# A change to a kernel

A Trainium2 kernel in raw Bass. Each change is traced through the code before it is run; then its result is given, and at the end why.

## The inputs

From the reference program:

~~~python
kernel_name = 'mk_decoder_postln_d1_seqx_r4_0be323'
~~~

The reference program's inputs, by name, type and shape:

~~~text
x: float32 [16, 256, 256]
ctx_1024: float32 [16, 256, 256]
L0_attn_A: float32 [256]
L0_attn_B: float32 [256, 256]
L0_attn_W: float32 [256, 256]
L0_attn_b: float32 [256]
L0_xattn_Wq: float32 [256, 256]
L0_xattn_bq: float32 [256]
L0_xattn_Wk: float32 [256, 256]
L0_xattn_bk: float32 [256]
L0_xattn_Wv: float32 [256, 256]
L0_xattn_bv: float32 [256]
L0_xattn_Wo: float32 [256, 256]
L0_xattn_bo: float32 [256]
L0_ffn_router_w1: float32 [256, 128]
L0_ffn_router_w2: float32 [128, 16]
L0_ffn_w1: float32 [16, 256, 512]
L0_ffn_w2: float32 [16, 256, 512]
L0_ffn_w3: float32 [16, 512, 256]
~~~

## The kernel

This version passes the check below. Parts that the changes do not touch are left out, as marked.

~~~python
from contextlib import ExitStack
import concourse.bass as bass
from concourse import mybir
F32 = mybir.dt.float32
F32R = mybir.dt.float32r
U32 = mybir.dt.uint32
BF16 = mybir.dt.bfloat16
ALU = mybir.AluOpType
ACT = mybir.ActivationFunctionType
AX = mybir.AxisListType
P = 128
NB = 16
S = 256
D = 256
KT = D // P
TT = S // P
NH = 16
DH = D // NH
HG = 4
NG = NH // HG
# ... lines 21 to 27 stand in the diff
FF = 512
FT = FF // P
NC2 = NB // 2
EPS = 1e-5
MASKED = -4e9
BIG = 3e38
class Iter:
# ... lines 35 to 38 left out
    def lin(self, a, c):
        return self.j * (self.unit * a) + (a * self.r + c)
    def pairs(self, a, d):
        return self.j * (self.unit // 2 * a) + a * ((self.r + d) // 2 + 1)
    def batch(self, d):
        return not self.fixed or 0 <= self.i + d < NB
    def at_least(self, n):
        return not self.fixed or self.i >= n
def counts(value):
    return not isinstance(value, int) or value > 0
# ... lines 49 to 52 left out
def refine_deviation(pool, met, var, guess, tmp, rstd, chain, before, ready):
    met()
    pool.tensor_scalar(rstd, var, EPS, None, ALU.add)
    pool.tensor_tensor(tmp, guess, guess, ALU.mult).then_inc(chain, 1)
    pool.wait_ge(chain, before + 1)
    pool.tensor_tensor(tmp, tmp, rstd, ALU.mult).then_inc(chain, 1)
    pool.wait_ge(chain, before + 2)
    met()
    pool.tensor_scalar(tmp, tmp, -0.5, 1.5, ALU.mult, ALU.add).then_inc(chain, 1)
    pool.wait_ge(chain, before + 3)
    pool.tensor_tensor(rstd, guess, tmp, ALU.mult).then_inc(ready, 1)
def mixing(nc, dram, keep):
    with ExitStack() as ctx:
        def sb(name, *shape, dt=F32):
            return ctx.enter_context(nc.sbuf_tensor(name, [P, *shape], dt))
        def ps(name):
            return ctx.enter_context(nc.psum_tensor(name, [P, 512], F32))
        def sem(name):
            return ctx.enter_context(nc.semaphore(name))
# ... lines 72 to 75 left out
        wo = sb("wo", NG, D)
        rw1 = sb("rw1", KT, HID)
        cos, sin = sb("cos", S), sb("sin", S)
# ... lines 79 to 84 left out
        xin = [sb(f"xin{n}", TT, D) for n in range(2)]
        state = sb("state", KT, S)
        xb = sb("xb", TT, D)
        pre = {n: sb(f"pre_{n}", TT, D) for n in "YO"}
        stats, mv, rstd = ({n: sb(f"{name}_{n}", TT, *rest) for n in "YO"}
                           for name, rest in (("stats", (6,)), ("mv", (2,)), ("rstd", ())))
        log, guess, newton = ({n: sb(f"{name}_{n}", TT) for n in "YO"} for name in ("log", "guess", "newton"))
        x1 = [sb(f"x1_{n}", TT, D) for n in range(4)]
# ... lines 93 to 99 stand in the diff
        q_stack = [sb(f"q_stack{n}", 2, NH // 2, S, dt=F32R) for n in range(2)]
        k_stack = [sb(f"k_stack{n}", NH // 2, S, dt=F32R) for n in range(2)]
        vp = [sb(f"vp{n}", TT, NH, 2 * DH) for n in range(2)]
        scored = [sb(f"scored{n}", TT, SPAN) for n in range(2)]
        nmax = [sb(f"nmax{n}", 32) for n in range(NG)]
        nmaxT = [sb(f"nmaxT{n}", P, dt=F32R) for n in range(2)]
        probsT = [sb(f"probsT{n}", HG, 2, SPAN) for n in range(2)]
# ... lines 107 to 110 left out
        attnT = [sb(f"attnT{n}", NG, S) for n in range(2)]
# ... lines 112 to 116 left out
        attn = [ps(f"attn{n}") for n in range(2)]
        dve_met, pool_met, sp_met = sem("dve_met"), sem("pool_met"), sem("sp_met")
        const_in = {n: sem(f"const_{n}") for n in ("wb", "ww", "wq", "wk", "wv", "wo", "rw1", "rope", "band", "ident",
                                                   "columns", "b_mix", "bv")}
        wo_zeroed, bf_ready = sem("wo_zeroed"), sem("bf_ready")
# ... lines 122 to 128 stand in the diff
        ln_chain, log_chain, guess_ready, newton_chain, rstd_ready = (
            {n: sem(f"{name}_{n}") for n in "YO"}
            for name in ("ln_chain", "log_chain", "guess_ready", "newton_chain", "rstd_ready"))
        x1_ready, x2_ready, x2_kept = sem("x1_ready"), sem("x2_ready"), sem("x2_kept")
        rope_chain = sem("rope_chain")
        rot_chain, rot_ready, turned, high_ready, low_ready, stacked = (
# ... lines 135 to 141 stand in the diff
        inverse_chain, inverse_ready = sem("inverse_chain"), sem("inverse_ready")
        weight = lambda name: dram[name].rearrange("(k p) n -> p k n", p=P)
        wo_rows = dram["WoT"].rearrange("(g q d) n -> q d g n", g=NG, q=HG)
        FIXED = 4 + 2 + NG
        PARTS = (("high", "high", "low"), ("high", "low", "high"))
        STACK_DMAS = 2 * 3
        block = ctx.enter_context(nc.Block())
        DELAY = {"U": -2, "Y": -2, "X": -1, "K": -1, "Q": -1, "V": -1, "O": 2, "OX": 2, "R": 2}
        def uses(it, name, before=0):
            return it.lin(1, 1 - DELAY[name] - before)
        def there(it, name):
            return it.batch(-DELAY[name])
        def bank(name):
            return work[0 if name in ORDER[0] else 1]
        def earlier(it, name):
            names = ORDER[0] if name in ORDER[0] else ORDER[1]
# ... lines 158 to 162 left out
            return None, 0
        def group(t, lag):
            return (t - lag) // HG
        def has(it, n):
            return it.batch(0) if n >= 0 else it.batch(-1)
# ... lines 168 to 175 stand in the diff
            load_x(0, 0)
            sp.dma_start(ww[:], weight("mix_WT")).then_inc(const_in["ww"], 16)
            load_c(0, 0)
            sp.dma_start(wk[:], weight("WkT")).then_inc(const_in["wk"], 16)
            sp.dma_start(cos[:], dram["cos"]).then_inc(const_in["rope"], 16)
            sp.dma_start(sin[:], dram["sin"]).then_inc(const_in["rope"], 16)
            sp.dma_start(wq[:], weight("WqT")).then_inc(const_in["wq"], 16)
            load_x(1, 1)
            sp.dma_start(wv[:], weight("WvT")).then_inc(const_in["wv"], 16)
            sp.wait_ge(wo_zeroed, 1)
            for q in range(HG):
                sp.dma_start(wo[32 * q:32 * q + DH, :, :], wo_rows[q]).then_inc(const_in["wo"], 16)
            sp.dma_start(wo[DH:DH + 1, 0, :], dram["bo"].partition_broadcast(1)).then_inc(const_in["wo"], 16)
            sp.dma_start(rw1[:], weight("rw1")).then_inc(const_in["rw1"], 16)
            sp.wait_ge(fixed_set, FIXED)
            def met():
                sp.sem_inc(sp_met, 1)
            def maxima(it, g):
                if has(it, g):
                    sp.wait_ge(nmax_kept, it.lin(NG, g + 1))
                    met()
                    par = (it.r + (g < 0)) % 2
# ... lines 198 to 221 stand in the diff
                        met()
                        sp.wait_ge(xb_ready, it.lin(1, 1))
# ... lines 224 to 242 stand in the diff
                for r in (2, 3, 4, 5):
                    step(Iter(j, r, 4))
            for i in (14, 15, 16, 17):
                step(Iter(0, i, 4))
            sp.wait_ge(x2_kept, 16 * NB + 1)
        @block.gpsimd
        def _(pool):
            nc.gpsimd.memset(wo[:], 0.0).then_inc(wo_zeroed, 1)
            for n in range(2):
# ... lines 252 to 264 stand in the diff
                                        ALU.subtract).then_inc(low_ready[which], 1)
            def inverse_deviation(it, n):
                pool.wait_ge(guess_ready[n], uses(it, n))
                refine_deviation(pool, met, mv[n][:, :, 1], guess[n][:], newton[n][:], rstd[n][:],
                                 newton_chain[n], it.lin(3, -3 * DELAY[n]), rstd_ready[n])
            def inverse_sums(it, g):
                b = g % 2
                pool.wait_ge(rough_ready, it.lin(NG, g + 1))
                nc.gpsimd.tensor_tensor(inverse[b][:], sums[b][:], rough[b][:], ALU.mult).then_inc(inverse_chain, 1)
                pool.wait_ge(inverse_chain, it.lin(2 * NG, 2 * g + 1))
                met()
                nc.gpsimd.tensor_scalar(inverse[b][:], inverse[b][:], -1.0, 2.0, ALU.mult, ALU.add).then_inc(inverse_chain, 1)
                pool.wait_ge(inverse_chain, it.lin(2 * NG, 2 * g + 2))
                nc.gpsimd.tensor_tensor(inverse[b][:], inverse[b][:], rough[b][:], ALU.mult).then_inc(inverse_ready, 1)
            def step(it):
# ... lines 280 to 300 stand in the diff
                    if not it.at_least(-1):
                        pool.wait_ge(const_in["b_mix"], 16)
                    else:
# ... lines 304 to 309 stand in the diff
                    inverse_sums(it, -1)
            for i in (-2, -1, 0, 1):
                step(Iter(0, i, 4))
            with pool.Fori(0, 3) as j:
# ... lines 314 to 318 left out
        def _(pe):
            def first_use(it, name, const, n=1):
                if it.fixed and it.i == DELAY[name]:
                    pe.wait_ge(const_in[const], 16 * n)
            def begin(it, name):
                other, before = earlier(it, name)
                if other is not None:
                    pe.wait_ge(freed[other], uses(it, other, before) + FREED_EARLY.get(other, 0))
                return bank(name)
            def heads(it, t):
                if it.batch(0):
                    par = it.r % 2
                    if counts(it.lin(NH, t - 1)):
                        pe.wait_ge(scored_ready, it.lin(NH, t - 1))
                    if t == 0:
                        for s in stacked:
                            pe.wait_ge(s, it.lin(16 * STACK_DMAS, 16 * STACK_DMAS))
                    for q in range(TT):
                        mm = nc.tensor.matmul(score[t % 2][:, q * SPAN:(q + 1) * SPAN],
                                              q_stack[par][0:TOP, t % 2, t // 2, q * P:(q + 1) * P],
                                              k_stack[par][0:TOP, t // 2, q * FIRST:q * FIRST + SPAN], start=True, stop=True)
                    mm.then_inc(score_ready, 1)
            def turn_maxima(it, t):
                g = group(t, 5)
                if has(it, g):
                    pe.wait_ge(scored_ready, it.lin(NH, HG * (g + 1)))
                    if counts(it.lin(NG, g - 3)):
                        pe.wait_ge(attnT_ready, it.lin(NG, g - 3))
                    nc.tensor.transpose(attn[g % 2][0:32, S:S + P], nmax[g % NG][:], ident[:]).then_inc(nmax_turned, 1)
            def turned_heads(it, t):
                u = t - LAG
                if has(it, u):
                    par = (it.r + (u < 0)) % 2
                    g, v = u // HG, u % NH
# ... lines 353 to 359 stand in the diff
                                     start=True, stop=False)
                    nc.tensor.matmul(out, k_stack[par][0:TOP + 1, f, k * P:(k + 1) * P],
# ... lines 362 to 368 stand in the diff
                    pe.wait_ge(freed["V"], it.lin(1, 1 if g >= 0 else 0))
                    if has(it, g + 2):
                        pe.wait_ge(nmax_kept, it.lin(NG, g + 3))
                    else:
                        pe.wait_ge(attnT_ready, it.lin(NG, g - 1))
                    for k in range(TT):
                        for q in range(HG):
                            mm = nc.tensor.matmul(attn[g % 2][32 * q:32 * q + 32, k * FIRST:k * FIRST + SPAN],
                                                  vp[vpar][:, k, HG * (g % NG) + q, :],
# ... lines 378 to 380 left out
            def project(it, name, w, x, turned_x=False):
                out = begin(it, name)
                for n in range(TT):
                    for k in range(KT):
                        cols = slice(n * P, (n + 1) * P)
# ... lines 386 to 394 left out
            def step(it):
                fill = it.fixed and it.i == -1
                for t in range(NH):
                    heads(it, t)
# ... lines 399 to 405 stand in the diff
                        pe.wait_ge(c_in[(it.r + 1) % 2], it.pairs(16, 1))
                        project(it, "K", wk, cT[(it.r + 1) % 2])
                    if t == 0 and there(it, "X"):
                        first_use(it, "X", "ident")
                        pe.wait_ge(x1_ready, it.lin(1, 2))
                        transposed(it, "X", x1[(it.r + 1) % 4])
                    if t == 3 and there(it, "Q"):
# ... lines 413 to 420 stand in the diff
                        for g in range(NG):
                            mm = nc.tensor.matmul(bank("O")[:, n * D:(n + 1) * D], attnT[it.r % 2][:, g, n * P:(n + 1) * P],
# ... lines 423 to 440 stand in the diff
                        pe.wait_ge(freed["OX"], uses(it, "OX") + FREED_EARLY["OX"])
                        w = begin(it, "R")
                        for k in range(KT):
                            mm = nc.tensor.matmul(w[:, 0:S], rw1[:, k, :], x2T[:, k, :],
                                                  start=(k == 0), stop=(k == KT - 1))
                        mm.then_inc(ready["R"], 1)
            for i in (-2, -1):
                step(Iter(0, i, 4))
            pe.wait_ge(bf_ready, 2)
            for i in (0, 1):
# ... lines 451 to 457 stand in the diff
                    step(Iter(j, r, 4))
            for i in (14, 15, 16, 17):
                step(Iter(0, i, 4))
        @block.scalar
        def _(act):
            act.dma_start(acol[:], dram["mix_A"]).then_inc(const_in["columns"], 16)
            act.dma_start(bq[:], dram["bq"]).then_inc(const_in["columns"], 16)
            act.dma_start(bk[:], dram["bk"]).then_inc(const_in["columns"], 16)
            act.dma_start(b_mix[:], dram["mix_b"].partition_broadcast(P)).then_inc(const_in["b_mix"], 16)
            act.dma_start(ident[:], dram["ident"]).then_inc(const_in["ident"], 16)
            act.dma_start(band[:], dram["band"].rearrange("(t p) k -> p t k", p=P)).then_inc(const_in["band"], 16)
            act.dma_start(bv[:], dram["bv"].partition_broadcast(P)).then_inc(const_in["bv"], 16)
            act.wait_ge(const_in["columns"], 48)
            act.sem_inc(x2_kept, 1)
            for name, n in FREED_EARLY.items():
                act.sem_inc(freed[name], n)
            act.preload_act_table_set("natural_log_exp_and_others")
            def exponentials(it, t):
                u = t - LAG
                if has(it, u):
                    g = u // HG
                    act.wait_ge(scoreT_ready, it.lin(NH, u + 1))
                    if counts(it.lin(NG, g - 1)):
                        act.wait_ge(attn_ready, it.lin(NG, g - 1))
                    nc.scalar.activation(probsT[g % 2][:, u % HG, :, :].rearrange("p a s -> p (a s)"),
# ... lines 483 to 496 stand in the diff
                    act.wait_ge(sums_log_ready, it.lin(NG, g + 1))
                    nc.scalar.activation(rough[g % 2][:], sums_log[:], ACT.Exp, scale=-1.0).then_inc(rough_ready, 1)
            def estimate(it, n):
                act.wait_ge(ln_chain[n], it.lin(2, 2 - 2 * DELAY[n]))
                estimate_deviation(act, mv[n][:, :, 1], log[n][:], guess[n][:], log_chain[n], it.lin(1, -DELAY[n]), guess_ready[n])
            def biased(it, which):
                name, bias = "KQ"[which], (bk, bq)[which]
                act.wait_ge(ready[name], uses(it, name))
                if it.at_least(0):
                    act.wait_ge(low_ready[which], it.lin(1, 1))
                for k in range(KT):
                    a = nc.scalar.activation(raw[which][:, k, :], bank(name)[:, k * S:(k + 1) * S],
                                             ACT.Identity, bias=bias[:, k:k + 1])
                a.then_inc(freed[name], 1)
            def heighten(it, which):
                act.wait_ge(turned[which], it.lin(1, 2))
                if it.at_least(0):
                    act.wait_ge(stacked[which], it.lin(16 * STACK_DMAS, 16 * STACK_DMAS))
                nc.scalar.copy(high[which][:], raw[which][:]).then_inc(high_ready[which], 1)
            def columns(it, name, out):
                act.wait_ge(ready[name], uses(it, name))
                nc.scalar.copy(out[:].rearrange("p k s -> p (k s)"), bank(name)[:]).then_inc(freed[name], 1)
# ... lines 519 to 544 stand in the diff
                        nc.scalar.copy(r1[:, bass.ds(it.lin(S, -2 * S), S)], bank("R")[:, 0:S]).then_inc(freed["R"], 1)
            for i in (-2, -1, 0, 1):
                step(Iter(0, i, 4))
            with act.Fori(0, 3) as j:
                for r in (2, 3, 4, 5):
# ... lines 550 to 553 left out
        def _(dve):
            for n in range(2):
                nc.vector.memset(vp[n][:], 1.0).then_inc(fixed_set, 1)
                nc.vector.memset(k_stack[n][TOP:P].bitcast(F32), 1.0).then_inc(fixed_set, 1)
            for n in range(NG):
                nc.vector.memset(nmax[n][:], 0.0).then_inc(fixed_set, 1)
            dve.wait_ge(const_in["columns"], 48)
            def met():
                dve.sem_inc(dve_met, 1)
            turn = [d ^ 4 for d in range(32)]
            sums_from = [DH + d % DH for d in range(32)]
            def maxima(it, t):
                if it.batch(0):
                    g = t // HG
                    if it.fixed and it.i == 0 and t == 0:
                        dve.wait_ge(fixed_set, FIXED)
                    dve.wait_ge(score_ready, it.lin(NH, t + 1))
                    if t % HG == 0 and it.at_least(1):
                        dve.wait_ge(nmax_turned, it.lin(NG, g - 3))
                    met()
                    for q in range(TT):
                        col = HG * (t % 2) + 2 * (t // 2 % 2) + q
                        op = nc.vector.tensor_tensor_reduce(
                            scored[t % 2][:, q, :], score[t % 2][:, q * SPAN:(q + 1) * SPAN], band[:, q, :],
                            -1.0, BIG, ALU.add, ALU.min, nmax[g][:, col:col + 1])
                    op.then_inc(scored_ready, 1)
            def statistics(it, n, added):
                dve.wait_ge(ready[n], uses(it, n))
                nc.vector.tensor_tensor(pre[n][:].rearrange("p t d -> p (t d)"), bank(n)[:],
                                        added[:].rearrange("p t d -> p (t d)"), ALU.add).then_inc(freed[n], 1)
                dve.wait_ge(freed[n], uses(it, n))
# ... lines 585 to 588 left out
                met()
# ... lines 590 to 592 left out
            def normalise(it, n, out, done):
                dve.wait_ge(rstd_ready[n], uses(it, n))
                for t in range(TT):
                    op = nc.vector.tensor_scalar(out[:, t, :], pre[n][:, t, :], mv[n][:, t, 0:1], rstd[n][:, t:t + 1],
                                                 ALU.subtract, ALU.mult)
                op.then_inc(done, 1)
            def rotated(it, which):
                dve.wait_ge(freed["KQ"[which]], uses(it, "KQ"[which]))
                met()
                nc.vector.stream_shuffle(rot[which][:].rearrange("p k s -> p (k s)"),
                                         raw[which][:].rearrange("p k s -> p (k s)"), turn).then_inc(rot_chain[which], 1)
                dve.wait_ge(rot_chain[which], it.lin(1, 2))
                if not which and not it.at_least(0):
                    dve.wait_ge(const_in["rope"], 32)
                nc.vector.tensor_tensor(rot[which][:], rot[which][:], sin[:].unsqueeze(1).to_broadcast([P, KT, S]),
                                        ALU.mult).then_inc(rot_ready[which], 1)
# ... lines 609 to 621 stand in the diff
                    if t == 3 and there(it, "K"):
# ... lines 623 to 640 stand in the diff
                        for const in ("ident", "band"):
# ... lines 642 to 648 stand in the diff
                        if not it.at_least(0):
                            dve.wait_ge(const_in["bv"], 16)
                            dve.wait_ge(fixed_set, FIXED)
                        for k in range(TT):
                            op = nc.vector.tensor_tensor(vp[(it.r + 1) % 2][:, k, :, 0:DH],
# ... lines 654 to 660 stand in the diff
            with dve.Fori(0, 3) as j:
                for r in (2, 3, 4, 5):
                    step(Iter(j, r, 4))
            for i in (14, 15, 16, 17):
                step(Iter(0, i, 4))
def routing(nc, dram, keep):
    G = NB * NE // P
    GB = NB // G
    with ExitStack() as ctx:
        def sb(name, *shape, dt=F32):
            return ctx.enter_context(nc.sbuf_tensor(name, [P, *shape], dt))
        def sem(name):
            return ctx.enter_context(nc.semaphore(name))
# ... lines 674 to 686 left out
        turned = [ctx.enter_context(nc.psum_tensor(f"turnedr{n}", [P, 512], F32)) for n in range(2 * G)]
        rw2_in, zeroed, placed, silu_done = sem("rw2_in"), sem("zeroed"), sem("placed"), sem("silu_done")
        logits_ready, nmax_ready, exp_done = sem("logits_ready"), sem("nmax_ready"), sem("exp_done")
        chain, picked, rows_turned = sem("chain"), sem("picked"), sem("rows_turned")
        acc_set = sem("acc_set")
        block = ctx.enter_context(nc.Block())
        @block.sync
        def _(sp):
            sp.dma_start(rw2[:], dram["rw2"]).then_inc(rw2_in, 16)
            sp.dma_start(row_base[:], dram["row_base"]).then_inc(rw2_in, 16)
            sp.dma_start(slot_base[:], dram["slot_base"]).then_inc(rw2_in, 16)
            for c in range(NC2):
                sp.dma_start(dram["acc"][c], dram["x2"][c * 2 * S:(c + 1) * 2 * S, :]).then_inc(acc_set, 16)
# ... lines 700 to 718 left out
        def _(pe):
# ... lines 720 to 728 left out
            for g in range(G):
                for n, src in enumerate((token, weight)):
                    nc.tensor.transpose(turned[2 * g + n][:, 0:P], src[g][:].rearrange("p a s -> p (a s)"),
                                        ident[:]).then_inc(rows_turned, 1)
        @block.vector
        def _(dve):
# ... lines 735 to 743 left out
            nc.vector.tensor_scalar(nmax[:], nmax[:], -1.0, None, ALU.mult).then_inc(nmax_ready, 1)
# ... lines 745 to 782 left out
def experts(nc, dram, keep):
    CB = NC2 // 2
    W = CB * P
    with ExitStack() as ctx:
        def sb(name, *shape, dt=F32):
            return ctx.enter_context(nc.sbuf_tensor(name, [P, *shape], dt))
        def ps(name):
            return ctx.enter_context(nc.psum_tensor(name, [P, 512], F32))
        def sem(name):
            return ctx.enter_context(nc.semaphore(name))
        ident, row_of, slot_of, weight_of = keep["ident"], keep["row_of"], keep["slot_of"], keep["weight_of"]
        SHAPES = ((KT, FF), (KT, FF), (FT, D))
        raw = [sb(f"raw{n}", *shape) for n, shape in enumerate(SHAPES)]
# ... lines 796 to 799 left out
        rows = sb("rows", NC2, D)
# ... lines 801 to 815 left out
        raw_in, w_hi_ready, w_lo_ready = sem("raw_in"), sem("w_hi_ready"), sem("w_lo_ready")
        rows_taken, slots_taken, pool_met = sem("rows_taken"), sem("slots_taken"), sem("pool_met3")
        rows_in = [sem(f"rows_in{n}") for n in range(2)]
        rows_turned, xT_hi_ready, xT_lo_ready = sem("rows_turned3"), sem("xT_hi_ready"), sem("xT_lo_ready")
        product_ready, gate_ready, hidden_ready = sem("product_ready"), sem("gate_ready"), sem("hidden_ready")
        h_hi_ready, h_lo_ready = sem("h_hi_ready"), sem("h_lo_ready")
        y_ready, y_scaled = sem("y_ready"), sem("y_scaled")
        added = [sem(f"added{c}") for c in range(NC2)]
        last_in = [sem(f"last_in{c}") for c in range(NC2)]
        log_chain, guess_ready, newton_chain = sem("log_chain3"), sem("guess_ready3"), sem("newton_chain3")
        ln, rstd_ready, ln_done, out_done = sem("ln"), sem("rstd_ready3"), sem("ln_done"), sem("out_done")
# ... lines 827 to 836 left out
        def _(sp):
            def load(it):
                if it.at_least(1):
                    sp.wait_ge(w_lo_ready, it.lin(3, 0))
                for n, name in enumerate(("w1", "w2", "w3")):
                    src = dram[name][bass.ds(it.i, 1)].rearrange("o (k p) f -> p (o k) f", p=P)
                    sp.dma_start(raw[n][:], src).then_inc(raw_in, 16)
            all_experts(sp, load)
            for c in range(NC2):
                sp.wait_ge(added[c], 16 * NE)
                sp.dma_start(last[:, c, :, :], dram["acc"][c].rearrange("(t p) d -> p t d", p=P)).then_inc(last_in[c], 16)
# ... lines 848 to 853 left out
        def _(pool):
            def gather(it, h):
                par = it.r % 2
# ... lines 857 to 859 left out
                for m in range(CB):
                    c = CB * h + m
                    nc.gpsimd.indirect_dma_start(
                        rows[:, c, :], None, dram["x2"],
                        bass.IndirectOffsetOnAxis(ap=rows_now[par][:, c:c + 1], axis=0)).then_inc(rows_in[h], 16)
# ... lines 865 to 869 left out
            def scatter(it, h):
                for m in range(CB):
# ... lines 872 to 876 left out
                    nc.gpsimd.indirect_dma_start(
                        dram["acc"][c], bass.IndirectOffsetOnAxis(ap=slots_now[it.r % 2][:, c:c + 1], axis=0),
                        y[m][:], None, compute_op=ALU.add).then_inc(added[c], 16)
# ... lines 880 to 903 left out
        def _(pe):
# ... lines 905 to 920 left out
            def up(it, h):
                par = it.r % 2
# ... lines 923 to 934 left out
            def down(it, h):
                par = it.r % 2
# ... lines 937 to 959 left out
        def _(act):
            def split_weights(it):
                par = it.r % 2
# ... lines 963 to 965 left out
                for n in range(3):
                    nc.scalar.copy(w_hi[par][n][:], raw[n][:]).then_inc(w_hi_ready, 1)
# ... lines 968 to 1018 left out
        def _(dve):
            def split_weights(it):
                par = it.r % 2
                for n in range(3):
                    dve.wait_ge(w_hi_ready, it.lin(3, n + 1))
                    nc.vector.tensor_tensor(w_lo[par][n][:], raw[n][:], w_hi[par][n][:], ALU.subtract).then_inc(w_lo_ready, 1)
# ... lines 1025 to 1033 left out
            def multiply(it, h):
                for f in range(FT):
# ... lines 1036 to 1038 left out
                    nc.vector.tensor_tensor(hidden[f % 2][:], gate[f % 2][:], value_bank[f % 2][:],
                                            ALU.mult).then_inc(hidden_ready, 1)
# ... lines 1041 to 1073 left out
def program(nc, dram):
    with ExitStack() as ctx:
        def sb(name, *shape):
            return ctx.enter_context(nc.sbuf_tensor(name, [P, *shape], F32))
# ... lines 1078 to 1086 left out
def kernel(**inputs):
# ... lines 1088 to 1104 left out
    rows = np.arange(P)
# ... lines 1106 to 1117 left out
    dram = {k: nc.dram_tensor(f"in_{k}", v.shape, F32, kind="ExternalInput").ap() for k, v in arrays.items()}
    dram["x2"] = nc.dram_tensor("x2_rows", (NB * S, D), F32, kind="Internal").ap()
    dram["acc"] = [nc.dram_tensor(f"acc_rows{c}", (2 * S, D), F32, kind="Internal").ap() for c in range(NC2)]
    dram["out"] = nc.dram_tensor("out_0", (NB, S, D), F32, kind="ExternalOutput").ap()
# ... lines 1122 to 1124 left out
~~~

## The check

Each version is built for the chip and then run in the instruction-level simulator with its race detector on. The run must end, and the outputs must be finite and agree with the reference within bounds. A version can fail by a data race, a semaphore race, a deadlock, NaN or inf, wrong values, a read of memory that it has not written, or a refusal by the build. The simulator fills memory that was never written with NaN and refuses most reads of bytes that still belong to an earlier tile.

## Change 1, to the kernel above

~~~diff
--- before.py
+++ after.py
@@ -21,7 +21,7 @@
 WINDOW = 50
 SPAN = P + WINDOW
 FIRST = P - WINDOW
-LAG = 10
+LAG = 9
 HID = 128
 NE = 16
 CAP = 64
@@ -93,7 +93,7 @@
         x1T = sb("x1T", KT, S)
         raw = [sb("raw_k", KT, S), sb("raw_q", KT, S)]
         rot = [sb("rot_k", KT, S), sb("rot_q", KT, S)]
-        rope = sb("rope", KT, S)
+        rope = [sb("rope_k", KT, S), sb("rope_q", KT, S)]
         high, low = ([sb(f"{name}_{x}", KT, S, dt=F32R) for x in "kq"] for name in ("high", "low"))
         STACK = 3 * DH
         TOP = 2 * STACK
@@ -122,7 +122,7 @@
         x_in = [sem(f"x_in{n}") for n in range(2)]
         c_in = [sem(f"c_in{n}") for n in range(2)]
         fixed_set = sem("fixed_set")
-        ORDER = (("X", "Q", "U", "OX"), ("K", "O", "Y", "V", "R"))
+        ORDER = (("X", "Q", "U", "Y", "OX"), ("K", "O", "V", "R"))
         ready, freed = ({n: sem(f"{what}_{n}") for names in ORDER for n in names} for what in ("ready", "freed"))
         FREED_EARLY = {"OX": 1, "R": 1}
         xb_ready = sem("xb_ready")
@@ -135,7 +135,8 @@
             [sem(f"{name}_{x}") for x in "kq"]
             for name in ("rot_chain", "rot_ready", "turned", "high_ready", "low_ready", "stacked"))
         score_ready, scored_ready = sem("score_ready"), sem("scored_ready")
-        nmax_turned, nmax_kept, nmax_in = sem("nmax_turned"), sem("nmax_kept"), sem("nmax_in")
+        nmax_turned, nmax_kept = sem("nmax_turned"), sem("nmax_kept")
+        nmax_in = [sem(f"nmax_in{n}") for n in range(2)]
         scoreT_ready, probs_ready = sem("scoreT_ready"), sem("probs_ready")
         attn_ready, attnT_ready = sem("attn_ready"), sem("attnT_ready")
         sums_ready, sums_log_ready, rough_ready = sem("sums_ready"), sem("sums_log_ready"), sem("rough_ready")
@@ -168,8 +169,8 @@
         @block.sync
         def _(sp):
             def load_x(par, b):
+                sp.dma_start(xin[par][:], dram["x"][b].rearrange("(t p) d -> p t d", p=P)).then_inc(x_in[par], 16)
                 sp.dma_start(xT[par][:], dram["xT"][b].rearrange("(k p) s -> p k s", p=P)).then_inc(x_in[par], 16)
-                sp.dma_start(xin[par][:], dram["x"][b].rearrange("(t p) d -> p t d", p=P)).then_inc(x_in[par], 16)
             def load_c(par, b):
                 sp.dma_start(cT[par][:], dram["cT"][b].rearrange("(k p) s -> p k s", p=P)).then_inc(c_in[par], 16)
             sp.dma_start(wb[:], weight("mix_BT")).then_inc(const_in["wb"], 16)
@@ -198,24 +199,21 @@
                     f = 2 * (g % NG)
                     for a in range(2):
                         sp.dma_start(q_stack[par][TOP:TOP + 1, a, f:f + 2, :].bitcast(F32),
-                                     nmaxT[g % 2][HG * a:HG * a + HG, :].bitcast(F32)).then_inc(nmax_in, 16)
-            def stack(it, which):
+                                     nmaxT[g % 2][HG * a:HG * a + HG, :].bitcast(F32)).then_inc(nmax_in[g % 2], 16)
+            def stack(it, which, kind):
+                part, landed = (high, high_ready) if kind == "high" else (low, low_ready)
                 par = (it.r + 1) % 2
-                if it.at_least(1):
-                    sp.wait_ge(scoreT_ready, it.lin(NH, 0))
-                for kind, part, landed in (("high", high, high_ready), ("low", low, low_ready)):
-                    sp.wait_ge(landed[which], it.lin(1, 2))
-                    met()
-                    for c in range(3):
-                        if PARTS[which][c] == kind:
-                            for a in range(2):
-                                rows = slice(STACK * a + DH * c, STACK * a + DH * c + DH)
-                                dst = q_stack[par][rows, a] if which else k_stack[par][rows]
-                                src = part[which][64 * a:64 * a + 64].rearrange("p f s -> p (f s)")
-                                sp.dma_start(dst.rearrange("d (k f) s -> d k (f s)", f=KT).bitcast(F32),
-                                             src.bitcast(F32)).then_inc(stacked[which], 16)
+                sp.wait_ge(landed[which], it.lin(1, 2))
+                met()
+                for c in range(3):
+                    if PARTS[which][c] == kind:
+                        for a in range(2):
+                            rows = slice(STACK * a + DH * c, STACK * a + DH * c + DH)
+                            dst = q_stack[par][rows, a] if which else k_stack[par][rows]
+                            src = part[which][64 * a:64 * a + 64].rearrange("p f s -> p (f s)")
+                            sp.dma_start(dst.rearrange("d (k f) s -> d k (f s)", f=KT).bitcast(F32),
+                                         src.bitcast(F32)).then_inc(stacked[which], 16)
             def step(it):
-                maxima(it, -1)
                 if it.batch(2):
                     if it.at_least(0):
                         sp.wait_ge(ready["V"], uses(it, "V", 1))
@@ -224,19 +222,24 @@
                         met()
                         load_x(it.r % 2, it.lin(1, 2))
                     load_c(it.r % 2, it.lin(1, 2))
+                maxima(it, -1)
                 maxima(it, 0)
                 if there(it, "K"):
-                    stack(it, 0)
+                    if it.at_least(1):
+                        sp.wait_ge(scoreT_ready, it.lin(NH, 0))
+                    stack(it, 0, "high")
                 maxima(it, 1)
                 if there(it, "Q"):
-                    stack(it, 1)
+                    stack(it, 0, "low")
+                    stack(it, 1, "high")
+                    stack(it, 1, "low")
+                maxima(it, 2)
                 if there(it, "O"):
                     sp.wait_ge(x2_ready, it.lin(1, -1))
                     sp.wait_ge(ready["OX"], uses(it, "OX"))
                     met()
                     sp.dma_start(dram["x2"][bass.ds(it.lin(S, -2 * S), S), :].rearrange("(t p) d -> p t d", p=P),
                                  x2cur[:]).then_inc(x2_kept, 16)
-                maxima(it, 2)
             for i in (-1, 0, 1):
                 step(Iter(0, i, 4))
             with sp.Fori(0, 3) as j:
@@ -252,13 +255,14 @@
                 nc.gpsimd.memset(q_stack[n][:].bitcast(F32), 0.0).then_inc(fixed_set, 1)
             def met():
                 pool.sem_inc(pool_met, 1)
+            def cosine(it, which):
+                pool.wait_ge(freed["KQ"[which]], uses(it, "KQ"[which]))
+                nc.gpsimd.tensor_tensor(rope[which][:], raw[which][:], cos[:].unsqueeze(1).to_broadcast([P, KT, S]),
+                                        ALU.mult).then_inc(rope_chain, 1)
             def rotate(it, which):
-                pool.wait_ge(freed["KQ"[which]], uses(it, "KQ"[which]))
-                nc.gpsimd.tensor_tensor(rope[:], raw[which][:], cos[:].unsqueeze(1).to_broadcast([P, KT, S]),
-                                        ALU.mult).then_inc(rope_chain, 1)
                 pool.wait_ge(rope_chain, it.lin(2, 3 + which))
                 pool.wait_ge(rot_ready[which], it.lin(1, 2))
-                nc.gpsimd.tensor_tensor(raw[which][:], rope[:], rot[which][:], ALU.add).then_inc(turned[which], 1)
+                nc.gpsimd.tensor_tensor(raw[which][:], rope[which][:], rot[which][:], ALU.add).then_inc(turned[which], 1)
             def lower(it, which):
                 pool.wait_ge(high_ready[which], it.lin(1, 2))
                 nc.gpsimd.tensor_tensor(low[which][:], raw[which][:], high[which][:].bitcast(F32),
@@ -280,21 +284,6 @@
                 behind = it.batch(-1)
                 if behind:
                     inverse_sums(it, -4)
-                if there(it, "K"):
-                    if not it.at_least(0):
-                        pool.wait_ge(const_in["rope"], 32)
-                    rotate(it, 0)
-                if behind:
-                    inverse_sums(it, -3)
-                if there(it, "Q"):
-                    lower(it, 0)
-                    rotate(it, 1)
-                if there(it, "O"):
-                    inverse_deviation(it, "O")
-                if behind:
-                    inverse_sums(it, -2)
-                if there(it, "Q"):
-                    lower(it, 1)
                 if there(it, "U"):
                     par = it.r % 2
                     pool.wait_ge(x_in[par], it.pairs(32, 2))
@@ -304,6 +293,22 @@
                         pool.wait_ge(x1_ready, it.lin(1, 2))
                     nc.gpsimd.tensor_tensor(xb[:], xin[par][:], b_mix[:].unsqueeze(1).to_broadcast([P, TT, D]),
                                             ALU.add).then_inc(xb_ready, 1)
+                if there(it, "K"):
+                    if not it.at_least(0):
+                        pool.wait_ge(const_in["rope"], 32)
+                    cosine(it, 0)
+                    rotate(it, 0)
+                    cosine(it, 1)
+                if behind:
+                    inverse_sums(it, -3)
+                if there(it, "Q"):
+                    rotate(it, 1)
+                    lower(it, 0)
+                    lower(it, 1)
+                if behind:
+                    inverse_sums(it, -2)
+                if there(it, "O"):
+                    inverse_deviation(it, "O")
                 if there(it, "Y"):
                     inverse_deviation(it, "Y")
                 if behind:
@@ -353,7 +358,7 @@
                     if counts(it.lin(NH, u - 1)):
                         pe.wait_ge(probs_ready, it.lin(NH, u - 1))
                     if u % HG == 0:
-                        pe.wait_ge(nmax_in, it.lin(32 * NG, 32 * (g + 1)))
+                        pe.wait_ge(nmax_in[g % 2], it.lin(16 * NG, 32 * (g // 2 + 1)))
                     f, k = v // 2, v % 2
                     out = scoreT[v % 2][:, 0:2 * SPAN]
                     nc.tensor.matmul(out, ident_bf[:], band_bf[:, k, :].unsqueeze(1).to_broadcast([P, 2, SPAN]),
@@ -362,7 +367,7 @@
                                      q_stack[par][0:TOP + 1, :, f, k * FIRST:k * FIRST + SPAN],
                                      start=False, stop=True).then_inc(scoreT_ready, 1)
             def gather(it, t):
-                g = group(t, 15)
+                g = group(t, 14)
                 if has(it, g):
                     vpar = (it.r + (g < 0)) % 2
                     pe.wait_ge(probs_ready, it.lin(NH, HG * (g + 1)))
@@ -399,7 +404,7 @@
                     if t in (1, 5, 9, 13):
                         turn_maxima(it, t)
                     turned_heads(it, t)
-                    if t in (3, 7, 11, 15):
+                    if t in (2, 6, 10, 14):
                         gather(it, t)
                     if t == (0 if fill else 1) and there(it, "K"):
                         first_use(it, "K", "wk")
@@ -413,8 +418,8 @@
                         first_use(it, "Q", "wq")
                         pe.wait_ge(freed["X"], uses(it, "X"))
                         project(it, "Q", wq, x1T)
-                    if t in (4, 5) and there(it, "O"):
-                        n = t - 4
+                    if t in (4, 7) and there(it, "O"):
+                        n = (t - 4) // 3
                         if n == 0:
                             begin(it, "O")
                             pe.wait_ge(attnT_ready, it.lin(NG, -NG))
@@ -423,18 +428,18 @@
                                                   wo[:, g, :], start=(g == 0), stop=(g == NG - 1))
                         if n == TT - 1:
                             mm.then_inc(ready["O"], 1)
-                    if t == 8 and there(it, "U"):
+                    if t == 5 and there(it, "U"):
                         first_use(it, "U", "wb")
                         pe.wait_ge(x_in[it.r % 2], it.pairs(32, 2))
                         project(it, "U", wb, xT[it.r % 2])
-                    if t == 10 and there(it, "Y"):
+                    if t == 8 and there(it, "Y"):
                         first_use(it, "Y", "ww")
                         pe.wait_ge(freed["U"], uses(it, "U"))
                         project(it, "Y", ww, state, turned_x=True)
-                    if t == 12 and there(it, "OX"):
+                    if t == 13 and there(it, "OX"):
                         pe.wait_ge(x2_ready, it.lin(1, -1))
                         transposed(it, "OX", x2cur)
-                    if t == 13 and there(it, "V"):
+                    if t == 11 and there(it, "V"):
                         first_use(it, "V", "wv")
                         project(it, "V", wv, cT[(it.r + 1) % 2], turned_x=True)
                     if t == 15 and there(it, "R"):
@@ -451,7 +456,7 @@
                 step(Iter(0, i, 4))
             pe.wait_ge(const_in["wo"], 16 * (HG + 1))
             pe.wait_ge(const_in["rw1"], 16)
-            pe.wait_ge(freed["U"], 4)
+            pe.wait_ge(freed["Y"], 4)
             pe.wait_ge(freed["V"], 3)
             with pe.Fori(0, 3) as j:
                 for r in (2, 3, 4, 5):
@@ -483,14 +488,14 @@
                                          scoreT[u % 2][:, 0:2 * SPAN], ACT.Exp,
                                          scale=1.0 / DH ** 0.5).then_inc(probs_ready, 1)
             def keep_maxima(it, t):
-                g = group(t, 6)
+                g = group(t, 5)
                 if has(it, g):
                     act.wait_ge(nmax_turned, it.lin(NG, g + 1))
-                    if counts(it.lin(32 * NG, 32 * (g - 1))):
-                        act.wait_ge(nmax_in, it.lin(32 * NG, 32 * (g - 1)))
+                    if counts(it.lin(16 * NG, 32 * (g // 2))):
+                        act.wait_ge(nmax_in[g % 2], it.lin(16 * NG, 32 * (g // 2)))
                     nc.scalar.copy(nmaxT[g % 2][0:2 * HG, :], attn[g % 2][0:2 * HG, S:S + P]).then_inc(nmax_kept, 1)
             def invert_sums(it, t):
-                g = group(t, 17)
+                g = group(t, 16)
                 if has(it, g):
                     act.wait_ge(sums_ready, it.lin(NG, g + 1))
                     nc.scalar.activation(sums_log[:], sums[g % 2][:], ACT.Ln).then_inc(sums_log_ready, 1)
@@ -519,26 +524,26 @@
             def step(it):
                 fill = it.fixed and it.i == -1
                 for t in range(NH):
+                    if t in (1, 5, 9, 13):
+                        keep_maxima(it, t)
                     exponentials(it, t)
-                    if t in (2, 6, 10, 14):
-                        keep_maxima(it, t)
                     if t == (1 if fill else 2) and there(it, "K"):
                         biased(it, 0)
                     if t == 1 and there(it, "X"):
                         columns(it, "X", x1T)
-                    if t in (1, 5, 9, 13):
+                    if t in (0, 4, 8, 12):
                         invert_sums(it, t)
                     if t == 4 and there(it, "Q"):
                         biased(it, 1)
-                    if t == 6 and there(it, "K"):
+                    if t == 5 and there(it, "K"):
                         heighten(it, 0)
-                    if t == 8 and there(it, "O"):
+                    if t == 9 and there(it, "O"):
                         estimate(it, "O")
-                    if t == 10 and there(it, "Q"):
+                    if t == 7 and there(it, "Q"):
                         heighten(it, 1)
-                    if t == 13 and there(it, "OX"):
+                    if t == 14 and there(it, "OX"):
                         columns(it, "OX", x2T)
-                    if t == 14 and there(it, "Y"):
+                    if t == 10 and there(it, "Y"):
                         estimate(it, "Y")
                     if t == 15 and there(it, "R"):
                         act.wait_ge(ready["R"], uses(it, "R"))
@@ -609,13 +614,13 @@
             def step(it):
                 for t in range(NH):
                     maxima(it, t)
-                    if t % 4 == 0 and it.batch(-1):
-                        g = group(t, 16)
+                    if t % 4 == 3 and has(it, group(t, 15)):
+                        g = group(t, 15)
                         dve.wait_ge(attn_ready, it.lin(NG, g + 1))
                         met()
                         nc.vector.stream_shuffle(sums[g % 2][:], attn[g % 2][:, 0:S], sums_from).then_inc(sums_ready, 1)
-                    if t % 4 == 3 and it.batch(-1):
-                        g = group(t, 19)
+                    if t % 4 == 2 and it.batch(-1):
+                        g = group(t, 18)
                         dve.wait_ge(inverse_ready, it.lin(NG, g + 1))
                         nc.vector.tensor_tensor(attnT[(it.r + 1) % 2][:, g % NG, :], attn[g % 2][:, 0:S], inverse[g % 2][:],
                                                 ALU.mult).then_inc(attnT_ready, 1)
@@ -623,18 +628,18 @@
                         rotated(it, 0)
                     if t == 5 and there(it, "Q"):
                         rotated(it, 1)
-                    if t == 6 and there(it, "O"):
+                    if t == 8 and there(it, "O"):
                         statistics(it, "O", x1[(it.r - 2) % 4])
-                    if t == 9 and there(it, "U"):
+                    if t == 6 and there(it, "U"):
                         dve.wait_ge(ready["U"], uses(it, "U"))
                         for k in range(KT):
                             op = nc.vector.tensor_tensor_scan(state[:, k, :], acol[:, k:k + 1].to_broadcast([P, S]),
                                                               bank("U")[:, k * S:(k + 1) * S], 0.0, ALU.mult, ALU.add)
                         op.then_inc(freed["U"], 1)
-                    if t == 10 and there(it, "O"):
+                    if t == 11 and there(it, "O"):
                         dve.wait_ge(x2_kept, it.lin(16, -31))
                         normalise(it, "O", x2cur, x2_ready)
-                    if t == 12 and there(it, "Y"):
+                    if t == 9 and there(it, "Y"):
                         dve.wait_ge(xb_ready, it.lin(1, 3))
                         statistics(it, "Y", xb)
                     if it.fixed and it.i == -2 and t == 14:
@@ -642,7 +647,7 @@
                             dve.wait_ge(const_in[const], 16)
                         nc.vector.tensor_copy(ident_bf[:], ident[:]).then_inc(bf_ready, 1)
                         nc.vector.tensor_copy(band_bf[:], band[:]).then_inc(bf_ready, 1)
-                    if t == 14 and there(it, "V"):
+                    if t == 12 and there(it, "V"):
                         dve.wait_ge(ready["V"], uses(it, "V"))
                         if it.at_least(1):
                             dve.wait_ge(attn_ready, it.lin(NG, 0))
@@ -654,7 +659,7 @@
                                                          bank("V")[:, k * D:(k + 1) * D].rearrange("p (h d) -> p h d", d=DH),
                                                          bv[:].rearrange("p (h d) -> p h d", d=DH), ALU.add)
                         op.then_inc(freed["V"], 1)
-                    if t == 15 and there(it, "Y"):
+                    if t == 13 and there(it, "Y"):
                         normalise(it, "Y", x1[(it.r + 2) % 4], x1_ready)
             for i in (-2, -1, 0, 1):
                 step(Iter(0, i, 4))
~~~

### Trace

1. The hunks in order:
- `LAG` goes from 10 to 9, moving `u = t - LAG` on PE and ACT.
- `rope` becomes two buffers, 2 KiB per partition more.
- `Y` moves from bank `work[1]` to `work[0]`, between U and OX.
- `nmax_in` becomes two semaphores by `g % 2`, with the waits in `turned_heads` and `keep_maxima` rewritten.
- `load_x` swaps its two DMAs.
- SP: `stack` is split by kind, the loads precede `maxima(-1)`, and `maxima(2)` precedes the x2 store.
- Pool: `cosine` is split from `rotate`, xb moves early, and O's deviation moves behind `inverse_sums(-2)`.
- PE: gather at t=2,6,10,14 with `group(t, 14)`; O at 4,7; U 5; Y 8; V 11; OX 13; `freed["Y"]` ≥ 4 before the loop.
- ACT: keep at 1,5,9,13, invert at 0,4,8,12; the `heighten`, `estimate` and OX slots move.
- DVE: sums at t%4==3 with lag 15, attnT at t%4==2 with lag 18; the O, U, Y and V slots move.

2. `nmax_in` counts. `lin(a, c)` is a·i + c. One group adds 2·16 = 32, and each parity has two groups per batch, 64. PE waits 64i + 32(g//2+1). For g=-1 that is 64i, every odd group of earlier batches. For g=0 and g=1 it is 64i+32; for g=-2 it is 64i. All are exact. ACT needs group g-2: 64i + 32(g//2), which for g=2 is 64i+32. Could two groups of one parity be in flight together? ACT copies g only after g-2 has landed in full, and SP waits for `nmax_kept`. The split fits the warning in the Trainium skill's DMA page against two in-flight DMAs sharing a partial count.

3. Maxima timing. PE turns g=-1,0,1,2 at t=1,5,9,13, and ACT keeps the same groups at the same t. PE first needs g=0 at t=9 (u=0), g=1 at t=13, g=-2 at t=1, g=-1 at t=5. Each was kept at least one slot group earlier. Does SP block any? `maxima(-1)` sits behind `ready["V"]` ≥ i+1 and `xb_ready` ≥ i+1, both from earlier steps. `maxima(1)` sits behind `stack(it, 0, "high")`, which needs `scoreT_ready` ≥ 16i (PE t=8) and `high_ready[0]` (ACT t=5). PE wants group 1 only at t=13. No cycle.

4. Bank `attn[b]`. Turning g waits for attnT of groups ≤ g-4: g=-1 at t=1 needs -5 (DVE t=14 of the step before), g=0 at 5 needs -4 (DVE t=2), g=1 at 9 needs -3 (t=6), g=2 at 13 needs -2 (t=10). Gather g then waits `nmax_kept` ≥ 4i+g+3, group g+2, turned one slot earlier: g=-3 at t=2 pairs with -1, and g=0 at t=14 with 2. So ACT's read, PE's write and DVE's reads of one bank do not overlap. At i=16, g=-2 has no g+2, and the else branch waits `attnT_ready` for g-2.

5. Gather inputs. g=0 at t=14 needs probabilities u ≤ 3, made at ACT t=12. `probsT` for group 0 is written from t=9 after `attn_ready` for group -2, gathered at PE t=6. For `vp`, DVE V at t=12 waits `attn_ready` ≥ 4i, and group -1 is gathered at t=10.

6. Sums. DVE takes groups -3,-2,-1,0 at t=3,7,11,15. Group 0 is guarded by `has(it, group(t, 15))`, so step 0 does it and step 16 does not. ACT inverts -4 at t=0, the group summed at t=15 before. Is `sums[g % 2]` still in use by g-2? Sums -3 follows attnT -5 and sums 0 follows attnT -2; each attnT waited `inverse_ready`, behind every reader. `rough` and `inverse` are protected through the same `sums_ready` chain.

7. Pool. Per step `rope_chain` gains two, starting at i=-1. After cosine 0 it is 2i+3, after cosine 1 2i+4; `rotate` waits `lin(2, 3 + which)`, a match. `rotate(0)` waits before cosine 1 is issued, so no other increment can meet it. With separate ropes, cosine 1 does not overwrite rotate 0's input. `raw` is overwritten by ACT only after `low_ready`. xb is now early: does Y of the step before still read it? `x1_ready` ≥ i+2 comes from DVE t=13 of step i-1, after the t=9 read. For i=-1 that is 1, supplied by step -2.

8. Pool deadlock check. `inverse_sums(-3)` now sits behind cosine 1, which needs `freed["Q"]` (ACT t=4). ACT there waits `sums_ready` for -3 (DVE t=3); DVE first needs inverse -4, the Pool's first item. DVE t=6 wants inverse -3, needing only DVE t=3 and t=5. `lower(0)` needs ACT t=5, which needs `turned[0]`, already issued. O's guess comes at ACT 9 and Y's at 10, against DVE 8 and 9; Pool takes inverse -2 first, wanted at DVE t=10. x2 normalise at 11 and x1 at 13 follow. No loop closes.

9. `stack`. The `scoreT_ready` wait now stands only before K high. The other three calls follow it on SP, and K and Q share delay -1, so it covers all. The six DMAs per `which` remain: K two high parts plus one low, times two; Q the same. `heighten` waits 96(i+1) before rewriting `high`; Pool's `lower` waits `high_ready`, so `low` is covered too. Row TOP of `q_stack` is outside the stacked rows.

10. Work banks. Slots in `work[0]` are X0, Q3, U5, Y8, OX13, matching ORDER; `work[1]` has K, O4-7, V11, R15. Part of `earlier` is left out. At i=2, X's printed-style wait on early-freed OX is satisfied by 1, so the true predecessor is Y of step 1. Y ran in steps -2..1, four times, and `pe.wait_ge(freed["Y"], 4)` closes this. V ran three times, also waited. Y needs `freed["U"]` (DVE t=6), V needs O freed (DVE t=8), OX needs Y freed (t=9) and `x2_ready` (t=11).

11. Shared buffers on DVE: `x1[(it.r - 2) % 4]` read at t=8 and `x1[(it.r + 2) % 4]` written at t=13 are the same buffer. Normalise Y waits `rstd_ready`, descended from statistics Y after the O read. `attnT[i % 2]` is read by O at PE 4 and 7; DVE waits `ready["O"]` at t=8, and its rewrite comes at the next step's t=2. `x2cur` at t=11 waits `x2_kept` = 16(i-2)+1, and SP's store waited `ready["OX"]`.

12. Loads. Both `x_in` consumers wait the full pair, so the swapped order changes nothing. `xT` is rewritten after V of step i-1, later on PE than U of i-2; `xin` after `xb_ready` ≥ i+1. Printed and estimated SBUF tiles of mixing come to about 180 KiB, well under 208 with the extra 2 KiB.

13. No fault follows. The riskiest access is X's transpose into `work[0]` at i=2, where Y was the last user; `pe.wait_ge(freed["Y"], 4)` closes it. The remaining doubt is the omitted part of `earlier` at the edge steps. The forecast is a pass.

Verdict before the run: it passes the check (chance of passing: 85 in 100).

### Result

The version passed the check. It also gave the right result on a Trainium2 chip.

## Why change 1 passed

A near version failed with a semaphore race:

~~~text
SemaphoreRace: SP (I-112) increments semaphore 172:nmax_in from 32 to 48 and is not ordered after PE (I-1409)'s wait for it >= 32, which can be met by SP (I-102) (incremented it to 16), SP (I-103) (incremented it to 32) and also by SP (I-103) (incremented it to 32) and this update: on hardware the wait may pass after either.
~~~

From that version to this one:

~~~diff
--- before.py
+++ after.py
@@ -136,5 +136,6 @@
             for name in ("rot_chain", "rot_ready", "turned", "high_ready", "low_ready", "stacked"))
         score_ready, scored_ready = sem("score_ready"), sem("scored_ready")
-        nmax_turned, nmax_kept, nmax_in = sem("nmax_turned"), sem("nmax_kept"), sem("nmax_in")
+        nmax_turned, nmax_kept = sem("nmax_turned"), sem("nmax_kept")
+        nmax_in = [sem(f"nmax_in{n}") for n in range(2)]
         scoreT_ready, probs_ready = sem("scoreT_ready"), sem("probs_ready")
         attn_ready, attnT_ready = sem("attn_ready"), sem("attnT_ready")
@@ -199,5 +200,5 @@
                     for a in range(2):
                         sp.dma_start(q_stack[par][TOP:TOP + 1, a, f:f + 2, :].bitcast(F32),
-                                     nmaxT[g % 2][HG * a:HG * a + HG, :].bitcast(F32)).then_inc(nmax_in, 16)
+                                     nmaxT[g % 2][HG * a:HG * a + HG, :].bitcast(F32)).then_inc(nmax_in[g % 2], 16)
             def stack(it, which, kind):
                 part, landed = (high, high_ready) if kind == "high" else (low, low_ready)
@@ -358,5 +359,5 @@
                         pe.wait_ge(probs_ready, it.lin(NH, u - 1))
                     if u % HG == 0:
-                        pe.wait_ge(nmax_in, it.lin(32 * NG, 32 * (g + 1)))
+                        pe.wait_ge(nmax_in[g % 2], it.lin(16 * NG, 32 * (g // 2 + 1)))
                     f, k = v // 2, v % 2
                     out = scoreT[v % 2][:, 0:2 * SPAN]
@@ -491,6 +492,6 @@
                 if has(it, g):
                     act.wait_ge(nmax_turned, it.lin(NG, g + 1))
-                    if counts(it.lin(32 * NG, 32 * (g - 1))):
-                        act.wait_ge(nmax_in, it.lin(32 * NG, 32 * (g - 1)))
+                    if counts(it.lin(16 * NG, 32 * (g // 2))):
+                        act.wait_ge(nmax_in[g % 2], it.lin(16 * NG, 32 * (g // 2)))
                     nc.scalar.copy(nmaxT[g % 2][0:2 * HG, :], attn[g % 2][0:2 * HG, S:S + P]).then_inc(nmax_kept, 1)
             def invert_sums(it, t):
~~~

The place most likely to break is the wait before a group's first turned head. In the new ACT step `keep_maxima(it, t)` runs at t=9, ahead of `exponentials(it, t)`. PE also turns group 1's maxima at t=9, before its `turned_heads` waits for group 0. So ACT can keep group 1, and SP can send its rows, while PE still waits for group 0.

With one semaphore that wait is for 32. In the near run I-102 and I-103 raise it to 16 and 32, and I-112 raises it to 48, ordered neither after PE's wait nor after those two increments. Each group adds 32 and group 0 of batch 0 is the first sent, so I-112 is group 1's first DMA. By the Trainium skill's DMA page, partial counts of two DMAs in flight can satisfy such a wait before the earlier data has landed.

The kernel before the change was protected by order. At t=10 ACT ran `exponentials`, which waits for a `scoreT_ready` that PE raises after its `nmax_in` wait, and only then `keep_maxima`.

Here `nmax_in[g % 2]` separates neighbouring groups. Group 2 shares group 0's semaphore, but ACT keeps it at t=13, after the exponentials of u=0 at t=9, which follow PE's wait. ACT also waits for group g-2 itself. The counts fit: two DMAs of 16 per group, two groups per parity and batch, so 64 per batch.

The trace in hindsight. Step 2 decided it: its counts (32 per group, 64i + 32(g//2+1), 64i+32) recount correctly. Its reason holds too: ACT copies a group only after group g-2 has landed in full, and SP waits for `nmax_kept`, so SP's next increment of a semaphore is ordered after the increments that PE's wait counted. It does not show that moving `keep_maxima` ahead of `exponentials` made the split necessary.

Step 8 is false in "needing only DVE t=3 and t=5": `rotate(it, 1)`, which needs DVE t=5, stands after `inverse_sums(it, -3)`, so t=5 is not needed.

Step 13 names the bank handover as the riskiest access; the near run points to `nmax_in`.

Step 10 rested on the left-out part of `earlier`, and step 12's "about 180 KiB" on an estimate. The pass settles that the build had space and that no race was reported at the edge steps. The separate chip result was also right.

To carry over. When a wait or copy is moved ahead of another on one engine, check whether the old order kept the next group's DMA increments behind a consumer's wait on a shared semaphore. If it did, follow each semaphore's next increment back to that consumer's wait or to the increments that the wait counted.
